# A change to a kernel

A Trainium2 kernel in raw Bass. Each change is traced through the code before it is run; then its result is given, and at the end why.

## The inputs

From the reference program:

~~~python
kernel_name = 'mk_gnn_preln_d4_gnn_r32_772ee2'
~~~

The reference program's inputs, by name, type and shape:

~~~text
x: float32 [3125, 96]
src: int32 [53125]
dst: int32 [53125]
edge_attr_4: float32 [53125, 4]
L0_gnn_W_in: float32 [96, 96]
L0_gnn_b_in: float32 [96]
L0_gnn_gcn_W: float32 [3, 96, 96]
L0_gnn_gcn_b: float32 [3, 96]
L0_gnn_W_out: float32 [96, 96]
L0_gnn_b_out: float32 [96]
L1_gnn_W_node: float32 [96, 96]
L1_gnn_b_node: float32 [96]
L1_gnn_g_node: float32 [96]
L1_gnn_beta_node: float32 [96]
L1_gnn_W_edge: float32 [4, 96]
L1_gnn_b_edge: float32 [96]
L1_gnn_g_edge: float32 [96]
L1_gnn_beta_edge: float32 [96]
L1_gnn_W_msg: float32 [288, 96]
L1_gnn_b_msg: float32 [96]
L1_gnn_g_msg: float32 [96]
L1_gnn_beta_msg: float32 [96]
L2_gnn_W: float32 [96, 96]
L2_gnn_att_src: float32 [96]
L2_gnn_att_dst: float32 [96]
L2_gnn_bias: float32 [96]
L3_gnn_Wl: float32 [96, 96]
L3_gnn_bl: float32 [96]
L3_gnn_Wr: float32 [96, 96]
L3_gnn_gamma: float32 [96]
L3_gnn_beta: float32 [96]
~~~

## The kernel

This version passes the check below. Parts that the changes do not touch are left out, as marked.

~~~python
import concourse.bass as bass
import numpy as np
from concourse import mybir
from contextlib import ExitStack
DT = mybir.dt
ALU = mybir.AluOpType
ACT = mybir.ActivationFunctionType
AX = mybir.AxisListType
N, E, D, DE = 3125, 53125, 96, 4
P = 125
B = N // P
T = E // P
W = 20
NWIN = -(-N // W)
NPAD = N + 1
U = 12
S = -(-(T + NWIN - 1) // U) * U
BANKS = 6
PER_WAIT = 4
REGS = U + U // PER_WAIT
HOTS = 16
RC, RR = 5, T // 5
ROUND = 12582912.0
G = 5
NG = B // G
STAT_GROUPS = [(i * 2000, 4, 500) for i in range(26)] + [(52000, 3, 375)]
STAT_AT = {l * 7 * B + 8 + 16 * i: 9 * l + i for l in range(3) for i in range(9)}
PB = [(b * 500, min(500, N - b * 500)) for b in range(7)]
DST = PB[-1:] + PB[:-1]
NCH = T // G
# ... lines 31 to 38 stand in the diff
BN_EPS = 1e-5
WEIGHT_BOUND = 1.0e30
STEPS = [(k, i) for k in range(len(DST)) for i in range(B)]
LEAD = 8
SLOTS = 6
ESLOTS = 3
NEG_SLOPE, SOFTMAX_EPS = 0.2, 1e-16
EXPONENT = 0x7F800000
LN_SCALE = 4096.0
def build_program(nc, x, dst_tiles, src_tiles, dst_lanes, dst_runs, src_runs, src_last_steps, edge_attr_T, weights_T,
                  weights_msg_edge, edge_W, edge_cols, bias_rows, out):
    fp32, fp16, bf16, i32, i16, u32 = DT.float32, DT.float16, DT.bfloat16, DT.int32, DT.int16, DT.uint32
    ctx = ExitStack()
    with ctx:
        def sb(name, shape, dt):
            return ctx.enter_context(nc.sbuf_tensor(name, shape, dt))
        def sem(name):
            return ctx.enter_context(nc.semaphore(name))
        def carver(region):
            at = [0]
            def take(lanes, words):
                piece = region[0:lanes, at[0]:at[0] + words]
                at[0] += words
                assert at[0] <= region.shape[1], at[0]
                return piece
# ... lines 64 to 68 left out
        CT_dram = nc.dram_tensor("lent_counts", [P, B - LENT, N], fp16).ap()
        F_runs = F_dram.rearrange("(p j) c -> p j c", p=P)
        S_runs = S_dram.rearrange("(p j) c -> p j c", p=P)
        CT = sb("counts_T", [P, B, NPAD], fp16)
        CT_words = CT[:, :, :].rearrange("p b n -> p (b n)").bitcast(fp32)
        NWORDS = B * NPAD // 2
        CT_own = [CT[:, :, :].rearrange("p b n -> p (b n)")[:, 0:(B - 1) * (NPAD + P)].rearrange("p (b w) -> p b w", b=B - 1)[:, :, 0:P],
# ... lines 76 to 78 left out
        AR = sb("arena", [128, 9125], fp32)
# ... lines 80 to 84 left out
        node_id = sb("node_id", [P, B], fp32)
# ... lines 86 to 89 left out
        row_of = sb("row_of", [P, 2, B], i32)
        bn_rows = sb("bn_rows", [P, 2, D], fp32)
        W3 = sb("W3", [D, D], fp32)
        eW = sb("eW", [96 + DE + 1, D], fp32)
# ... lines 94 to 96 left out
        take = carver(CT_words[:, NWORDS - SETUP:NWORDS])
        rows = take(1, 8 * T).rearrange("p (r t) -> p r t", r=8)
        rows_i = take(1, 2 * T).bitcast(i32).rearrange("p (r t) -> p r t", r=2)
        cols = take(RR, 3 * RC).rearrange("p (r c) -> p r c", r=3)
        e_dst = take(RR, RC * P).bitcast(i32)
        e_src = take(RR, RC * P).bitcast(i32)
        f_q, f_r = take(RR, RC * P), take(RR, RC * P)
        sel = take(RR, RC * S // 2).bitcast(fp16).rearrange("p (c s) -> p c s", c=RC)
        sel_a = take(RR, S // 2).bitcast(fp16)
        tq = take(RR, 4 * RC * P // 2 ).bitcast(fp16).rearrange("p (q c i) -> p q c i", q=4, c=RC)
        wrow = take(P, S)
        trow = take(P, S)
        take = carver(AR)
# ... lines 110 to 112 left out
        slot_table = take(1, S // U * REGS).bitcast(i32).rearrange("p (g r) -> p g r", r=REGS)
        steps_upto = take(1, 2 * P).bitcast(i32)
# ... lines 115 to 117 left out
        run_ring = take(P, 2 * T).bitcast(i32).rearrange("p (r t) -> p r t", r=2)
        node_edge, counted = take(P, 2 * B), take(P, 2 * B)
        run_last = take(P, 1).bitcast(i32)
        ones_b = take(P, 1).bitcast(bf16)[:, 0:1]
        wlast, wdiv = below_words[0:1, 0:S], below_words[0:1, S:2 * S]
        wsign = [below_words[0:P, 2 * S:3 * S], below_words[0:P, 4 * S:5 * S]]
        iota_w = below_words[:, 3 * S:3 * S + B * W // 2].bitcast(i16)
        upto_col = counted[:, 2 * B - 2:2 * B]
        hotsL = below_words[:, 3 * S + B * W // 2:3 * S + B * W // 2 + HOTS * 64]
        onehotL = hotsL.bitcast(bf16).rearrange("p (r k) -> p r k", r=HOTS)[:, :, 0:P]
        X_words = X[:, :, :].rearrange("p b c -> p (b c)")
        onehotR = [half[:, r * (B * W // 2):(r + 1) * (B * W // 2)].bitcast(fp16) for half in (hotsR, X_words) for r in range(HOTS // 2)]
        def hot(s):
            return (s - (S - HOTS // 2)) % HOTS
        iota_n = X[:, :, :].rearrange("p b c -> p (b c)").bitcast(i16)[:, 0:3126]
        take = carver(AR)
        take(P, 4 * G * P)
        squares = take(P, G * P)
        SO, Dr = (take(P, 2 * G * D).rearrange("p (s k c) -> p s k c", s=2, k=G) for _ in range(2))
        same = take(P, T)
        QB = take(P, 2 * G * D).rearrange("p (s k c) -> p s k c", s=2, k=G)
        take(P, 4 * G)
        Z = take(P, 4 * G * D).rearrange("p (s k c) -> p s k c", s=4, k=G)
        dst_last = take(P, 1).bitcast(i32)
# ... lines 142 to 148 stand in the diff
                                               *range(5150, 5150 + 10 * P, P)]]
# ... lines 150 to 164 stand in the diff
        acc = take(P, 500)
        att = take(P, SLOTS * 500).rearrange("p (s n) -> p s n", s=SLOTS)
        dst_rows = take(P, 4 * 500).rearrange("p (s r n) -> p s r n", s=2, r=2)
        OX = take(P, 4 * D).rearrange("p (c d) -> p c d", c=4)
        outF = take(D + 1, 500)
        a_src_abs, a_src_lin, a_src_key = take(P, B), take(P, B), take(P, B)
        ends = take(P, 2)
        span, inv_span = take(P, 1), take(P, 1)
        cmax, dst_lin, dst_abs = (take(P, B) for _ in range(3))
        deg = sb("deg", [P, B], fp32)
        valid = sb("valid", [P, B], fp32)
        a_src, a_dst = valid[:, :], dinv[:, :]
        dst_first = sb("dst_first", [P, 1], i32)
        H = AR[0:P, 0:2400].rearrange("p (b c) -> p b c", c=D)
        SPL = AR[0:P, 2400:4800].bitcast(fp16).rearrange("p (s b c) -> p s b c", s=2, c=D)
        take = carver(AR[:, 4800:6000])
        top_spread = take(P, P)
        maxima = take(P, len(PB))
        top, half_scale, unscale = take(P, 1), take(P, 1), take(P, 1)
        dinv_unscaled = take(P, B)
        spare = take(P, 2 * 500)
        attr = spare[0:96 + DE + 1, :].rearrange("p (s w) -> p s w", s=2)
        tcol = spare[0:D, 0:D + 1]
        Y = AR[0:P, 2400:4800].rearrange("p (b c) -> p b c", c=D)
        TB = AR[0:D + 1, 6000:9125]
        TMP = [AR[0:P, 6000 + n0:6000 + n0 + nn // P * D].rearrange("p (b c) -> p b c", c=D) for n0, nn in PB]
        PS = ctx.enter_context(nc.psum_tensor("PS", [128, 4096], fp32))
# ... lines 192 to 199 left out
        gathered = PS[0:D, 3072:3572]
        slots = [PS[0:P, 512 * k:512 * k + B * W] for k in range(BANKS)]
        PSO = [PS[0:D + 1, 512 * k:512 * k + 512] for k in range(2)]
        EXPS = [PS[0:P, 512 * k:512 * k + 512] for k in range(2, 5)]
        side = PS[0:P, 2560:3072]
        lin_row, abs_row = PS[0:P, 3072:3584], PS[0:P, 3584:4096]
        PSA = lin_row.rearrange("p (c n) -> p c n", c=4)
        outT = abs_row.rearrange("p (c n) -> p c n", c=4)
        att_w = sem("att_w")
        ends_ready, ends_psum = sem("ends_ready"), sem("ends_psum")
        att_cols, max_step, acc_T, terms_ready, row_psum, row_sbuf = (
            sem("att_cols"), sem("max_step"), sem("acc_T"), sem("terms_ready"), sem("row_psum"), sem("row_sbuf"))
        abs_done, att_added, exp_done, w_done, att_psum = (
            sem("abs_done"), sem("att_added"), sem("exp_done"), sem("w_done"), sem("att_psum"))
        out_sbuf, out_T, out_read = sem("out_sbuf"), sem("out_T"), sem("out_read")
        ox_ready, tanh_done = sem("ox_ready"), sem("tanh_done")
        d_zero = [sem(f"d_zero{k}") for k in range(5)]
        zeros_set = sem("zeros_set")
        ct_done, ct_stored, ct_back = sem("ct_done"), sem("ct_stored"), sem("ct_back")
        split_p, src_loaded, src_read = sem("split_p"), sem("src_loaded"), sem("src_read")
        last_rows = sem("last_rows")
        src_hots, src_hots_used, by_pe_ready, y_free = (
            sem("src_hots"), sem("src_hots_used"), sem("by_pe_ready"), sem("y_free"))
        attr_ones, sq_read, sq_total = sem("attr_ones"), sem("sq_read"), sem("sq_total")
# ... lines 224 to 231 stand in the diff
        pq_ready, p_stored, q_stored, q_first, d_scattered = (
            sem("pq_ready"), sem("p_stored"), sem("q_stored"), sem("q_first"), sem("d_scattered"))
        pre_psum, pre_relu, src_in, z_ready, q_step, s_step, y_done, sq_done, sq_summed, rpart_psum = (
            sem("pre_psum"), sem("pre_relu"), sem("src_in"), sem("z_ready"), sem("q_step"), sem("s_step"), sem("y_done"),
            sem("sq_done"), sem("sq_summed"), sem("rpart_psum"))
        last_idx, last_here, tails_hot, lanes_iota = sem("last_idx"), sem("last_here"), sem("tails_hot"), sem("lanes_iota")
        ld_dst, ld_last, node_part_done, layer_done = sem("ld_dst"), sem("ld_last"), sem("node_part_done"), sem("layer_done")
        def reach(eng, s, v):
            if not isinstance(v, int) or v > 0:
                eng.wait_ge(s, v)
        def chunks(eng, body):
            for c in range(5):
                body(0, c)
            with eng.Fori(0, (NCH - 9) // 4) as it:
                for c in range(5, 9):
                    body(it, c)
            for c in range(5, 9):
                body((NCH - 9) // 4, c)
        def ring(it, c, n):
            return c % n, it * (4 // n) + c // n
        def gathers_upto(it, c):
            slot, used = ring(it, c, 4)
            if isinstance(it, int) and it == 0 and c < BY_PE:
                return 16 * G * (used + 1)
            return used * (16 * (G - 1)) + 16 * (G - 1) + (32 if slot == 0 else 16)
        def share_at(it, c):
# ... lines 258 to 263 stand in the diff
        pool_consts = sem("pool_consts")
        dve_chain = sem("dve_chain")
        step_rows, step_cols, tile_tables, step_tables, step_tables_used = (
            sem("step_rows"), sem("step_cols"), sem("tile_tables"), sem("step_tables"), sem("step_tables_used"))
        runs_below, runs_below_sum, run_rows_known, runs_counted = (
            sem("runs_below"), sem("runs_below_sum"), sem("run_rows_known"), sem("runs_counted"))
        run_rows_here = [sem(f"run_rows_here{k}") for k in range(2)]
        upto_cols, win_tables, win_iota, hots_zero = sem("upto_cols"), sem("win_tables"), sem("win_iota"), sem("hots_zero")
        onehots, step_counts, window_out, slot_free = sem("onehots"), sem("step_counts"), sem("window_out"), sem("slot_free")
        h_ready, hT_psum, hT_sbuf = sem("h_ready"), sem("hT_psum"), sem("hT_sbuf")
        prod_psum, prod_used = sem("prod_psum"), sem("prod_used")
        top_ready = sem("top_ready")
        split_ready, agg_psum, agg_sbuf = sem("split_ready"), sem("agg_psum"), sem("agg_sbuf")
        var_ready, std_ready = sem("var_ready"), sem("std_ready")
        y_ready, bn_sum = sem("y_ready"), sem("bn_sum")
        tb_ones = sem("tb_ones")
        out_ready, stored = sem("out_ready"), sem("stored")
        block = ctx.enter_context(nc.Block())
        @block.sync
        def _(sp):
            sp.dma_start(rows_i[:, 0, :], dst_lanes[0:1, :]).then_inc(ld_rows, 16)
            sp.dma_start(rows_i[:, 1, :], dst_lanes[P - 1:P, :]).then_inc(ld_rows, 16)
            sp.dma_start(e_dst.rearrange("p (c i) -> p c i", c=RC), dst_tiles.rearrange("(c r) i -> r c i", c=RC)).then_inc(ld_edges, 16)
            sp.dma_start(e_src.rearrange("p (c i) -> p c i", c=RC), src_tiles.rearrange("(c r) i -> r c i", c=RC)).then_inc(ld_edges, 16)
            with nc.allow_non_contiguous_dma(reason="the last dst of each run"):
                sp.dma_start(run_last, dst_runs[:, T - 1:T]).then_inc(ld_edges, 16)
# ... lines 290 to 295 left out
            for t in range(4):
                sp.dma_start(eW[32 * t:32 * t + DE + 1, :], edge_W).then_inc(ld_e, 16)
# ... lines 298 to 300 left out
            sp.dma_start(X[:, :, :], x.rearrange("(b p) c -> p b c", p=P)).then_inc(ld_x, 16)
            sp.wait_ge(zeros_set, 1)
            sp.wait_ge(attr_ones, 1)
            sp.wait_ge(ct_done, 1)
            sp.dma_start(CT_dram, CT_lent).then_inc(ct_stored, 16)
            for i, (e0, tiles, n) in enumerate(STAT_GROUPS):
                if i >= 2:
                    sp.wait_ge(stat_pre, 4 * (i - 1))
                for t in range(tiles):
                    sp.dma_start(attr[32 * t:32 * t + DE, i % 2, 0:n], edge_attr_T[:, e0 + t * n:e0 + t * n + n]).then_inc(ld_attr[i % 2], 16)
                if i < ZERO_GROUPS:
                    for t in range(5):
                        reach(sp, d_zero[t], 16 * i)
                        w0 = (5 * i + t) * ZW
                        sp.dma_start(F_dram.rearrange("(p j) c -> p (j c)", p=P)[:, w0:w0 + ZW], zeros[:, :]).then_inc(d_zero[t], 16)
            sp.wait_ge(layer_done, 1)
            for k in range(3):
                sp.dma_start(WT[0:D, k, :], weights_T[8 + k]).then_inc(ld_w, 16)
            sp.dma_start(WT[D:D + 1, 0:3, :], bias_rows[8:11].rearrange("(o k) c -> o k c", o=1)).then_inc(ld_w, 16)
            for k in range(4):
                sp.dma_start(ROWS[:, k, :], bias_rows[14 + k:15 + k, :].to_broadcast([P, D])).then_inc(ld_p, 16)
            sp.dma_start(dst_sb, dst_runs).then_inc(ld_dst, 16)
            sp.wait_ge(pq_ready, 1)
# ... lines 324 to 344 stand in the diff
                    with nc.allow_non_contiguous_dma(reason="the last dst of each run"):
                        sp.dma_start(dst_last, dst_runs[:, T - 1:T]).then_inc(ld_last, 16)
                reach(sp, z_ready, i - 1)
                sp.dma_start(Dr[:, slot, :, :], F_runs[:, bass.ds(i * G, G), :]).then_inc(ld_d[slot], 16)
            def store(it, c):
                i = it * 4 + c
                sp.wait_ge(s_step, i * G + G)
                sp.dma_start(S_runs[:, bass.ds(i * G, G), :], SO[:, c % 2, :, :]).then_inc(st_s[c % 2], 16)
            def load_src(g):
# ... lines 354 to 368 stand in the diff
            store((NCH - 9) // 4, 7)
            store((NCH - 9) // 4, 8)
            sp.wait_ge(src_hots_used, GROUPS * B)
            sp.wait_ge(rpart_psum, NCH)
            sp.dma_start(CT_lent, CT_dram).then_inc(ct_back, 16)
            sp.wait_ge(layer_done, 2)
            for k, row in enumerate((18, 19, 20, 9)):
                sp.dma_start(ROWS[:, k, :], bias_rows[row:row + 1, :].to_broadcast([P, D])).then_inc(ld_p, 16)
            sp.wait_ge(layer_done, 3)
            for k in range(2):
                sp.dma_start(ROWS[:, k, :], bias_rows[21 + k:22 + k, :].to_broadcast([P, D])).then_inc(ld_p, 16)
            for g in range(NG):
                sp.wait_ge(out_ready, g + 1)
                sp.dma_start(out.rearrange("(b p) c -> p b c", p=P)[:, G * g:G * g + G, :], X[:, G * g:G * g + G, :]
                             ).then_inc(stored, 16)
            sp.wait_ge(stored, 16 * NG)
        @block.gpsimd
        def _(pool):
            pool.iota(iota_s, pattern=[[1, S]], base=0, channel_multiplier=0).then_inc(pool_consts, 1)
            pool.iota(iota_n, pattern=[[1, 3126]], base=0, channel_multiplier=0).then_inc(pool_consts, 1)
            pool.iota(node_id[:, :], pattern=[[P, B]], base=0, channel_multiplier=1,
                      allow_small_or_imprecise_dtypes=True).then_inc(pool_consts, 1)
            pool.memset(ident[:, :], 0.0).then_inc(pool_consts, 1)
            pool.memset(ones[:, :], 1.0).then_inc(pool_consts, 1)
            pool.memset(ones_b, 1.0).then_inc(pool_consts, 1)
            pool.wait_ge(pool_consts, 6)
            pool.affine_select(out=ident[:, :], in_=ident[:, :], compare_op=ALU.not_equal, fill=1.0,
# ... lines 396 to 403 left out
            pool.iota(iota_w, pattern=[[1, B * W]], base=0, channel_multiplier=0).then_inc(win_iota, 1)
            pool.wait_ge(run_rows_known, 1)
            pool.memset(zeros[:, :], 0.0).then_inc(zeros_set, 1)
            pool.wait_ge(win_tables, 2)
            for q in range(2):
                for b in range(B):
                    n = q * B + b
                    if n >= 2:
                        pool.wait_ge(runs_counted, n - 1)
                    pool.indirect_dma_start(out=run_ring[:, n % 2, :], out_offset=None, in_=dst_runs,
                                            in_offset=bass.IndirectOffsetOnAxis(ap=row_of[:, q, b:b + 1].bitcast(u32), axis=0)
                                            ).then_inc(run_rows_here[n % 2], 16)
            pool.wait_ge(pq_ready, 1)
            for k in range(5):
                pool.wait_ge(d_zero[k], 16 * ZERO_GROUPS)
            for b in range(B):
                pool.indirect_dma_start(out=F_dram, out_offset=bass.IndirectOffsetOnAxis(ap=row_of[:, 0, b:b + 1].bitcast(u32), axis=0),
                                        in_=H[:, b, :], in_offset=None, bounds_check=E - 1, oob_is_err=False
                                        ).then_inc(d_scattered, 16)
            pool.wait_ge(q_stored, 16)
            pool.wait_ge(q_step, 1)
            pool.indirect_dma_start(out=QB[:, 0, 0, :], out_offset=None, in_=Q_dram,
# ... lines 426 to 439 stand in the diff
                      allow_small_or_imprecise_dtypes=True).then_inc(lanes_iota, 1)
            for k in range(2):
                pool.wait_ge(st_s[k], 16 * (NCH // 2 + (k == 0)))
            pool.wait_ge(last_idx, 1)
            for b in range(B):
                pool.indirect_dma_start(out=H[:, b, :], out_offset=None, in_=S_dram,
                                        in_offset=bass.IndirectOffsetOnAxis(ap=row_of[:, 1, b:b + 1].bitcast(u32), axis=0)
                                        ).then_inc(last_here, 16)
            for j, (k, i) in enumerate(STEPS):
                nn = DST[k][1]
                v = att[:, j % SLOTS, 0:nn]
                if i == 0:
                    pool.wait_ge(row_sbuf, 2 * k + 2)
                pool.wait_ge(abs_done, j + 1)
                pool.tensor_tensor(v, v, dst_rows[:, k % 2, 0, 0:nn], ALU.add).then_inc(att_added, 1)
        @block.vector
        def _(dve):
            chain = [0]
            def link(ins):
                chain[0] += 1
                ins.then_inc(dve_chain, 1)
                dve.wait_ge(dve_chain, chain[0])
# ... lines 462 to 467 left out
            floor_div(r_w1[:, T - 1:T], rows_i[:, 1, T - 1:T], W)
            link(dve.tensor_tensor(r_d[:, 0:T - 1], r_w0[:, 1:T], r_w0[:, 0:T - 1], ALU.subtract))
            link(dve.tensor_tensor(r_d[:, T - 1:T], r_w1[:, T - 1:T], r_w0[:, T - 1:T], ALU.subtract))
# ... lines 471 to 474 left out
            link(dve.tensor_tensor(r_o, r_o, iota_s[0:1, 0:T], ALU.add))
            link(dve.memset(r_next, 30000.0))
            link(dve.tensor_copy(r_next[:, 0:T - 1], r_o[:, 1:T]))
# ... lines 478 to 501 left out
            link(dve.tensor_scalar(node_edge[:, 0:B], node_id[:, :], 0.5, None, ALU.add))
            link(dve.tensor_scalar(node_edge[:, B:2 * B], node_id[:, :], 0.5, None, ALU.subtract))
# ... lines 504 to 526 left out
            for s in range(S):
# ... lines 528 to 530 left out
                dve.tensor_scalar(onehotL[:, r, :], iota_w[:, 0:P], keyL[:, s:s + 1], None, ALU.is_equal)
                dve.tensor_scalar(onehotR[r], iota_w[:, :], keyR[:, s:s + 1], None, ALU.is_equal).then_inc(onehots, 1)
            dve.wait_ge(runs_counted, 2 * B)
            link(dve.tensor_scalar(counted, counted, 0.5, 0.5 * T, ALU.mult, ALU.add))
            link(dve.scalar_tensor_tensor(upto_pos[:, :, :], upto_pos[:, :, :], float(T),
# ... lines 536 to 582 left out
            def find_scale():
# ... lines 584 to 590 left out
                link(dve.tensor_scalar(top.bitcast(i32), top.bitcast(i32), EXPONENT, None, ALU.bitwise_and))
# ... lines 592 to 595 left out
            def split(scale, scaled_first):
                reach(dve, agg_psum, len(PB) * n_split[0])
# ... lines 598 to 663 left out
            def relu_to_y(bl, ps, g):
                dve.tensor_scalar(NF[:, bl, :], ps, 0.0, None, ALU.max).then_inc(prod_used, 1)
# ... lines 666 to 692 left out
            dve.memset(ea, 1.0).then_inc(ea_ones, 1)
            dve.wait_ge(ld_dst, 16)
            link(dve.tensor_copy(dst_first[:, :], dst_sb[:, 0:1]))
            dve.tensor_tensor(same[:, 1:T], dst_sb[:, 1:T], dst_sb[:, 0:T - 1], ALU.is_equal).then_inc(q_step, 1)
# ... lines 697 to 702 left out
            floor_div(lnm[:, :], upto_pos[:, 0, :], T)
            link(dve.tensor_scalar(lnm[:, :], lnm[:, :], -float(T), None, ALU.mult))
# ... lines 705 to 709 left out
            dve.engine_nop().then_inc(pq_ready, 1)
            products(copy_to(Y))
            dve.engine_nop().then_inc(pq_ready, 1)
# ... lines 713 to 715 left out
            dve.engine_nop().then_inc(pq_ready, 1)
            dve.wait_ge(prod_psum, n_prod[0] + 1)
            dve.tensor_reduce(top, PO[n_prod[0] % 2][0:P, 0, 0:P], AX.X, ALU.max).then_inc(prod_used, 1)
            n_prod[0] += 1
            dve.wait_ge(prod_used, n_prod[0])
            link(dve.tensor_scalar(top, top, 1.0e-30, None, ALU.max))
            link(dve.tensor_scalar(top.bitcast(i32), top.bitcast(i32), EXPONENT, None, ALU.bitwise_and))
            link(dve.tensor_scalar(p_scales[:, 1:2], top, 2.0 ** -14, None, ALU.mult))
            link(dve.reciprocal(p_scales[:, 0:1], p_scales[:, 1:2]))
            link(dve.tensor_scalar(PH[:, 0, :, :], Y, p_scales[:, 0:1], None, ALU.mult))
            link(dve.scalar_tensor_tensor(PH[:, 1, :, :], Y, p_scales[:, 0:1], PH[:, 0, :, :], ALU.mult, ALU.subtract))
            dve.engine_nop().then_inc(split_p, 1)
            dve.wait_ge(ld_p, 16 * 8)
            dve.wait_ge(p_stored, 16)
            def squares_summed():
                dve.wait_ge(std_ready, n_chain[0] + 1)
                dve.engine_nop().then_inc(y_free, 1)
            batch_norm(NF, Y, ROWS[:, 0:1, :], ROWS[:, 1:2, :],
                       use=lambda bl: link(dve.tensor_tensor(X[:, bl, :], X[:, bl, :], NF[:, bl, :], ALU.add)),
                       then=squares_summed)
            dve.engine_nop().then_inc(node_part_done, 1)
            def hots_of(g, q):
# ... lines 738 to 748 stand in the diff
                    dve.wait_ge(q_first, 16)
                    return
                prev = QB[:, slot, k - 1, :] if k else QB[:, 1 - slot, G - 1, :]
                dve.wait_ge(q_step, i * G + k)
                dve.scalar_tensor_tensor(QB[:, slot, k, :], prev, same[:, bass.ds(i * G + k, 1)], Dr[:, slot, k, :],
                                         ALU.mult, ALU.add).then_inc(q_step, 1)
            def step_s(it, c, k):
                (slot, used), i, y = ring(it, c, 2), it * 4 + c, Z[:, c % 4, k, :]
                if k == 0:
                    dve.wait_ge(y_done, i + 1)
                    reach(dve, st_s[slot], used * 16)
                if isinstance(i, int) and i + k == 0:
                    dve.tensor_copy(SO[:, 0, 0, :], y).then_inc(s_step, 1)
                    return
                prev = SO[:, slot, k - 1, :] if k else SO[:, 1 - slot, G - 1, :]
                dve.wait_ge(s_step, i * G + k)
                dve.scalar_tensor_tensor(SO[:, slot, k, :], prev, same[:, bass.ds(i * G + k, 1)], y,
                                         ALU.mult, ALU.add).then_inc(s_step, 1)
            def add_squares(it, c):
                i = it * 4 + c
                dve.wait_ge(sq_done, i + 1)
                if isinstance(i, int) and i == 0:
# ... lines 771 to 774 left out
            def edge_step(it, c):
                (slot, used), i, z = ring(it, c, 4), it * 4 + c, Z[:, c % 4, :, :]
# ... lines 777 to 780 left out
                if isinstance(i, int) and i < BY_PE:
                    dve.wait_ge(rows_here[slot], gathers_upto(it, c))
                    dve.tensor_tensor(z, psR[c % 2], z, ALU.add).then_inc(src_in, 1)
                else:
                    dve.tensor_copy(z[:, G - 1, :], psR[c % 2][:, G - 1, :]).then_inc(last_rows, 1)
                    dve.wait_ge(rows_here[slot], gathers_upto(it, c))
                    dve.tensor_tensor(z[:, 0:G - 1, :], psR[c % 2][:, 0:G - 1, :], z[:, 0:G - 1, :], ALU.add).then_inc(src_in, 1)
                    dve.wait_ge(last_rows, i - (BY_PE - 1))
                dve.wait_ge(ld_d[c % 2], ring(it, c, 2)[1] * 16 + 16)
# ... lines 790 to 799 left out
            for k in range(G):
                step_s((NCH - 9) // 4, 8, k)
            add_squares((NCH - 9) // 4, 8)
            mean, scale = bn_rows[:, 0, :], bn_rows[:, 1, :]
            dve.wait_ge(s_step, T)
# ... lines 805 to 809 left out
            link(dve.tensor_scalar(lnv[:, :], node_id[:, :], node_id[:, 0:1], None, ALU.subtract))
            link(dve.tensor_scalar(lnv[:, :], lnv[:, :], lnm[:, 0:1], -1.0, ALU.subtract, ALU.mult))
            dve.wait_ge(st_s[1], 16 * (NCH // 2))
            for b in range(B):
                dve.tensor_scalar(tail_hot[b], iota_f, lnv[:, b:b + 1], None, ALU.is_equal).then_inc(tails_hot, 1)
# ... lines 815 to 865 left out
            def greatest(j):
# ... lines 867 to 869 left out
                reach(dve, max_step, j)
# ... lines 871 to 873 left out
                if i == B - 1:
                    reach(dve, acc_T, k)
# ... lines 876 to 946 left out
        def _(pe):
# ... lines 948 to 980 left out
            for g in range(S // U):
                _, regs = nc.values_load_multi_w_load_instructions(
                    slot_table[0:1, g, :], engines=[mybir.EngineType.PE], min_val=0, max_val=512 * (BANKS - 1),
                    skip_runtime_bounds_check_because="remainders by the number of banks, times a bank, and windows clamped to the last")
                for j in range(U):
# ... lines 986 to 990 left out
                    pe.matmul(PS[0:P, bass.ds(regs[j], B * W)], onehotL[:, hot(s), :], onehotR[hot(s)], start=False, stop=True,
# ... lines 992 to 1019 left out
            def feature_matmuls(i):
                _, tiles, n = STAT_GROUPS[i]
                pe.wait_ge(ld_attr[i % 2], 64 * (i // 2) + 16 * tiles)
                reach(pe, stat_sums, i)
                for t in range(tiles):
                    pe.matmul(psF[t][:, 0:n], eW[32 * t:32 * t + DE + 1, :], attr[32 * t:32 * t + DE + 1, i % 2, 0:n],
                              start=True, stop=True).then_inc(stat_pre, 1)
            def edge_sums(w, layer=None):
                done = len(PB) * n_agg[0]
                n_agg[0] += 1
                def src_block(k, b, first=False, final=False):
                    n0, nn = PB[k]
                    for s in range(2):
                        last = pe.matmul(PS[0:D, 512 * (k % 2):512 * (k % 2) + nn],
                                         SPL[:, s, b, :] if isinstance(b, int) else SPL[:, s, bass.ds(b, 1), :].rearrange("p o c -> p (o c)"),
                                         CT[:, b, n0:n0 + nn] if isinstance(b, int) else CT[:, bass.ds(b, 1), n0:n0 + nn].rearrange("p o n -> p (o n)"),
                                         start=first and s == 0, stop=final and s == 1)
                    return last
                def product(k):
                    n0, nn = PB[k]
                    pe.wait_ge(agg_sbuf, done + k + 1)
                    reach(pe, prod_used, n_prod[0] - 1)
# ... lines 1042 to 1046 left out
                for k in range(len(PB)):
                    reach(pe, agg_sbuf, done + k - 1)
# ... lines 1049 to 1065 left out
            for l in range(3):
                pe.wait_ge(top_ready, l + 1)
                reach(pe, prod_used, n_prod[0] - 1)
                pe.matmul(POA[n_prod[0] % 2][0:P, 0, 0:P], top_spread, ident[:, :], start=True, stop=True).then_inc(prod_psum, 1)
                n_prod[0] += 1
                edge_sums(1 + l, l)
            transposes()
            pe.wait_ge(stat_sums, len(STAT_GROUPS))
            products(4, D)
            pe.wait_ge(edge_const, 1)
            pe.matmul(PS[0:D + 1, 0:D], tcol, W3[:, :], start=True, stop=True).then_inc(edge_const_psum, 1)
            transposes(grouped=True)
            pe.wait_ge(tb_ones, 2)
            products(7, D + 1)
            products(6, D)
            products(5, D + 1)
            pe.wait_ge(top_ready, 4)
            pe.wait_ge(prod_used, n_prod[0] - 1)
            pe.matmul(PO[n_prod[0] % 2][0:P, 0, 0:P], top_spread, ident[:, :], start=True, stop=True).then_inc(prod_psum, 1)
            n_prod[0] += 1
            n_bn = [0]
            def sums_over_lanes(*rows):
                for r in rows:
                    n_bn[0] += 1
                    pe.wait_ge(y_ready, n_bn[0])
                    pe.matmul(PS[0:P, 0:D], ones[:, :], bn_rows[:, r, :], start=True, stop=True).then_inc(bn_sum, 1)
# ... lines 1092 to 1098 stand in the diff
                    last = pe.matmul(psE[:, k, :], eW[0:DE + 1, :], ea[:, slot, k * P:(k + 1) * P], start=True, stop=True)
                last.then_inc(pre_psum, 1)
            def edge_step(it, c):
                i = it * 4 + c
                pe.wait_ge(pre_relu, i + 1)
                reach(pe, src_in, i - 1)
                joined = not isinstance(i, int) or i >= BY_PE
                for k in range(G):
                    last = pe.matmul(psR[c % 2][:, k, :], RE[:, c % 2, k * P:(k + 1) * P], W3[:, :],
                                     start=True, stop=not (joined and k == G - 1))
                if joined:
                    pe.wait_ge(by_pe_ready, it + 1)
                    last = pe.matmul(psR[c % 2][:, G - 1, :], by_pe[:, (c - BY_PE) * P:(c - BY_PE + 1) * P], ident[0:D, 0:D],
                                     start=False, stop=True)
                last.then_inc(rpart_psum, 1)
                if before(it, c + 1):
                    pre(it, c + 1)
                share = share_at(it, c)
                if share is not None:
                    gather_share(*share)
            def gather_share(g, q):
                if q == 0:
                    pe.wait_ge(split_p, 1)
# ... lines 1122 to 1129 stand in the diff
            pe.wait_ge(sq_summed, NCH)
            pe.matmul(msg_sq, ones[:, :], sq_acc, start=True, stop=True).then_inc(sq_total, 1)
            pe.wait_ge(s_step, T)
            pe.wait_ge(sq_read, 1)
            for g in range(NG):
                pe.wait_ge(tails_hot, G * (g + 1))
                if g >= 2:
                    pe.wait_ge(prod_used, n_prod[0] - 1)
                for k in range(G):
                    last = pe.matmul(PO[n_prod[0] % 2][0:P, k, 0:D], tail_hot[g * G + k], SO[:, 0, G - 1, :], start=True, stop=True)
                last.then_inc(prod_psum, 1)
                n_prod[0] += 1
            sums_over_lanes(0)
            transposes(grouped=True)
            pe.wait_ge(ld_w, 208)
            pe.wait_ge(att_w, 1)
            products(0, D, more=ecols[:, 0:2])
            pe.wait_ge(prod_used, n_prod[0])
            def transposed_max(k):
                pe.wait_ge(max_step, B * (k + 1))
                reach(pe, row_sbuf, 2 * k)
                for c in range(DST[k][1] // P):
                    last = pe.transpose(PSA[:, c, 0:P], acc[:, c * P:(c + 1) * P], ident[:, :])
# ... lines 1153 to 1155 left out
            def dst_terms_rows(k):
                n0, nn = DST[k]
                reach(pe, out_read, k - 1)
# ... lines 1159 to 1163 left out
            def out_transposed(k):
                pe.wait_ge(out_sbuf, k + 1)
                reach(pe, row_sbuf, 2 * min(k + 2, len(DST)))
# ... lines 1167 to 1175 left out
            for j, (k, i) in enumerate(STEPS):
                nn = DST[k][1]
                if i == 0:
                    reach(pe, out_sbuf, k - 1)
# ... lines 1180 to 1195 left out
        def _(act):
# ... lines 1197 to 1211 left out
            def feature_sums(i):
                _, tiles, n = STAT_GROUPS[i]
# ... lines 1214 to 1244 left out
            for w in range(NWIN):
                if w % 8 == 0:
                    n = min(8, NWIN - 1 - w)
                    _, upto = nc.values_load_multi_w_load_instructions(
# ... lines 1249 to 1279 left out
            def features(it, c):
                i = it * 4 + c
                act.wait_ge(pre_psum, i + 1)
                reach(act, rpart_psum, i - 1)
                act.activation(RE[:, c % 2, :].rearrange("p (k n) -> p k n", k=G), psE, ACT.Relu).then_inc(pre_relu, 1)
            def edge_step(it, c):
                i, y = it * 4 + c, Z[:, c % 4, :, :].rearrange("p k c -> p (k c)")
                if before(it, c + 1):
                    features(it, c + 1)
                share = share_at(it, c)
                if share is not None and share[1] == 3:
                    g = share[0]
                    act.wait_ge(src_hots_used, g * B + B)
                    act.wait_ge(rpart_psum, i + 1)
                    act.activation(by_pe, gathered, ACT.Copy, scale=p_scales[0:D, 1:2]).then_inc(by_pe_ready, 1)
# ... lines 1295 to 1297 left out
                reach(act, sq_summed, i)
# ... lines 1299 to 1306 left out
            def rows_to_sbuf(k):
                nn = DST[k][1]
                reach(act, att_added, B * (k - 1))
# ... lines 1310 to 1312 left out
            def magnitudes(j):
# ... lines 1314 to 1317 left out
                reach(act, att_psum, j + 1 - SLOTS)
                act.activation(att[:, j % SLOTS, 0:nn], dst_rows[:, k % 2, 1, 0:nn], ACT.Abs, bias=a_src_abs[:, i:i + 1]
                               ).then_inc(abs_done, 1)
            def exponent(j):
# ... lines 1322 to 1324 left out
                reach(act, w_done, j + 1 - ESLOTS)
                act.activation(EXPS[j % ESLOTS][:, 0:nn], att[:, j % SLOTS, 0:nn], ACT.Exp, bias=a_src_lin[:, i:i + 1]
                               ).then_inc(exp_done, 1)
            def out_to_sbuf(k):
                nn = DST[k][1]
                act.wait_ge(att_psum, B * (k + 1))
                reach(act, out_T, k)
# ... lines 1332 to 1346 left out
                if k and i == 7:
                    out_to_sbuf(k - 1)
                if k and i == 13:
                    tanh_of(k - 1)
            out_to_sbuf(len(DST) - 1)
            tanh_of(len(DST) - 1)
            root(lnv[:, :])
            transposes()
            n_prod[0] += NG
            agg_out()
            n_prod[0] += len(PB)
            root(bn_rows[:, 1:2, :])
def layout(i):
    def c(a):
        return np.ascontiguousarray(a)
    zeros = np.zeros(D, np.float32)
    gcn = "L0_gnn_gcn_"
    weights = [i["L0_gnn_W_in"].T, *(i[gcn + "W"][k].T for k in range(3)), i["L0_gnn_W_out"].T, i["L1_gnn_W_node"],
               i["L1_gnn_W_msg"][0:D], i["L1_gnn_W_msg"][D:2 * D], i["L2_gnn_W"], i["L3_gnn_Wr"].T, i["L3_gnn_Wl"].T]
    rows = [i["L0_gnn_b_in"], zeros, zeros, zeros, i["L0_gnn_b_out"], i["L1_gnn_b_node"], zeros, i["L1_gnn_b_msg"],
            zeros, i["L3_gnn_bl"], zeros, *i[gcn + "b"],
            *(i["L1_gnn_" + k] for k in ("g_node", "beta_node", "g_msg", "beta_msg")),
            *(i["L2_gnn_" + k] for k in ("att_src", "att_dst", "bias")), i["L3_gnn_gamma"], i["L3_gnn_beta"]]
# ... lines 1370 to 1376 stand in the diff
                edge_cols=c(np.stack([i["L1_gnn_g_edge"], i["L1_gnn_beta_edge"]], 1)), bias_rows=c(np.stack(rows)))
def kernel(**inputs):
    import concourse.bacc as bacc
    from concourse.bass_utils import run_bass_kernel_spmd
    arrays = layout({name: np.asarray(a) for name, a in inputs.items()})
    nc = bacc.Bacc("TRN2", target_bir_lowering=False, num_devices=1)
    tensors = {name: nc.dram_tensor(name, a.shape, mybir.dt.from_np(a.dtype), kind="ExternalInput").ap()
               for name, a in arrays.items()}
    out = nc.dram_tensor("out", (N, D), mybir.dt.float32, kind="ExternalOutput").ap()
    build_program(nc, **tensors, out=out)
    return run_bass_kernel_spmd(nc, [arrays], core_ids=[0]).results[0]["out"]
~~~

## The check

Each version is built for the chip and then run in the instruction-level simulator with its race detector on. The run must end, and the outputs must be finite and agree with the reference within bounds. A version can fail by a data race, a semaphore race, a deadlock, NaN or inf, wrong values, a read of memory that it has not written, or a refusal by the build. The simulator fills memory that was never written with NaN and refuses most reads of bytes that still belong to an earlier tile.

## Change 1, to the kernel above

~~~diff
--- before.py
+++ after.py
@@ -31,8 +31,8 @@
 BY_PE = 5
 GROUPS = (NCH - BY_PE) // 4
 SHARES = ((0, 7), (7, 13), (13, 19), (19, B))
-HOT_RING = 5
-LENT = 20
+HOT_SLOTS = 14
+LENT = 19
 ZW = 340
 ZERO_GROUPS = T * D // ZW // 5
 LN_EPS = 1e-5
@@ -142,7 +142,6 @@
         iota_f = squares[:, 500:500 + P]
         Y2 = squares[:, 0:G * D]
         sq_acc = take(P, G * D)
-        src_idx = take(P, 4 * G).bitcast(i32).rearrange("p (s k) -> p s k", s=4)
         msq = same[:, 0:D]
         dst_sb = QB[:, :, :, :].rearrange("p s k c -> p (s k c)")[:, 0:T].bitcast(i32)
         tail_hot = [AR[0:P, w:w + P] for w in [*range(2400, 2400 + 4 * P, P), *range(3605, 3605 + 11 * P, P),
@@ -150,15 +149,15 @@
         TAILS = AR[0:P, 6450:8850].rearrange("p (b c) -> p b c", c=D)
         CT_lent = CT[:, LENT:B, 0:N]
         take = carver(CT_words[:, LENT * NPAD // 2:])
-        ea = take(DE + 1, 2 * G * P).rearrange("p (s w) -> p s w", s=2)
+        ea = take(DE + 1, 4 * G * P).rearrange("p (s w) -> p s w", s=4)
         RE = take(D, 2 * G * P).rearrange("p (s w) -> p s w", s=2)
         PH = take(P, B * D).bitcast(fp16).rearrange("p (s b c) -> p s b c", s=2, c=D)
-        node_words = CT_words[:, LENT * NPAD // 2 + 4 * G * P + B * D:][:, 0:B * D]
-        src_hot = take(P, HOT_RING * 250).bitcast(fp16).rearrange("p (r n) -> p r n", r=HOT_RING)
+        src_idx = take(P, T).bitcast(i32)
+        NF = CT_words[:, NWORDS - B * D:].rearrange("p (b c) -> p b c", c=D)
+        by_pe = take(D, 500)
         src_32 = take(P, 500).bitcast(i32)
         src_16 = take(P, 250).bitcast(i16)
-        by_pe = take(D, 500)
-        NF = node_words.rearrange("p (b c) -> p b c", c=D)
+        src_hot = [w.bitcast(fp16) for w in [AR[0:P, 250 * r:250 * r + 250] for r in range(HOT_SLOTS - 4)] + [take(P, 250) for _ in range(4)]]
         p_scales = sb("p_scales", [P, 2], fp32)
         take = carver(AR)
         HS = take(P, B * (D + 1)).rearrange("p (b c) -> p b c", b=B)
@@ -224,8 +223,8 @@
         ld_attr = [sem(f"ld_attr{k}") for k in range(2)]
         ea_ones, stat_pre, feat_here, stat_sums = sem("ea_ones"), sem("stat_pre"), sem("feat_here"), sem("stat_sums")
         edge_shift, edge_const, edge_const_psum, ld_e = sem("edge_shift"), sem("edge_const"), sem("edge_const_psum"), sem("ld_e")
-        ld_ea = [sem(f"ld_ea{k}") for k in range(2)]
-        ld_idx = [sem(f"ld_idx{k}") for k in range(4)]
+        ld_ea = [sem(f"ld_ea{k}") for k in range(4)]
+        ld_idx = sem("ld_idx")
         ld_d = [sem(f"ld_d{k}") for k in range(2)]
         st_s = [sem(f"st_s{k}") for k in range(2)]
         rows_here = [sem(f"rows_here{k}") for k in range(4)]
@@ -258,6 +257,8 @@
             if isinstance(it, int):
                 return (0, c - 1) if it == 0 and 1 <= c < BY_PE else None
             return it + 1, c - BY_PE
+        def hot_slot(q, b):
+            return b - SHARES[q][0] + q % 2 * (HOT_SLOTS // 2)
         def before(it, c, end=NCH):
             return not isinstance(it, int) or 4 * it + c < end
         ld_edges, ld_rows, ld_w, ld_x, ld_p = sem("ld_edges"), sem("ld_rows"), sem("ld_w"), sem("ld_x"), sem("ld_p")
@@ -324,21 +325,14 @@
             sp.dma_start(Q_dram.rearrange("(b p) c -> p b c", p=P), H).then_inc(q_stored, 16)
             sp.wait_ge(pq_ready, 2)
             sp.dma_start(P_dram.rearrange("(b p) c -> p b c", p=P), Y).then_inc(p_stored, 16)
-            def load_idx(it, c):
-                slot, used = ring(it, c, 4)
-                i = it * 4 + c
-                if not (isinstance(i, int) and i < 4):
-                    sp.wait_ge(rows_here[slot], gathers_upto(it, c - 4) if isinstance(i, int) and i < 2 * BY_PE else
-                               gathers_upto(it, c) - 16 * (G - 1))
-                sp.dma_start(src_idx[:, slot, :], src_runs[:, bass.ds((it * 4 + c) * G, G)]).then_inc(ld_idx[slot], 16)
-            sp.wait_ge(pq_ready, 3)
-            for c in range(4):
-                load_idx(0, c)
             sp.wait_ge(ea_ones, 1)
-            def load_attr_and_dst(it, c):
+            sp.dma_start(src_idx, src_runs).then_inc(ld_idx, 16)
+            def load_attr(it, c):
+                (slot, used), i = ring(it, c, 4), it * 4 + c
+                reach(sp, pre_psum, i - 3)
+                sp.dma_start(ea[0:DE, slot, :], edge_attr_T[:, bass.ds(i * (G * P), G * P)]).then_inc(ld_ea[slot], 16)
+            def load_dst(it, c):
                 slot, i = c % 2, it * 4 + c
-                reach(sp, pre_psum, i - 1)
-                sp.dma_start(ea[0:DE, slot, :], edge_attr_T[:, bass.ds(i * (G * P), G * P)]).then_inc(ld_ea[slot], 16)
                 if isinstance(i, int) and i == 0:
                     sp.wait_ge(y_free, 1)
                     sp.wait_ge(d_scattered, 16 * B)
@@ -354,15 +348,19 @@
                 reach(sp, src_read, g)
                 sp.dma_start(src_32, src_last_steps[:, bass.ds(g * (4 * P) + BY_PE * P, 4 * P)].to_broadcast([P, 4 * P])).then_inc(src_loaded, 16)
             def traffic(it, c):
-                if not isinstance(it, int) and c == BY_PE:
-                    load_src(it + 1)
-                if c and before(it, c + 3):
-                    load_idx(it, c + 3)
+                if before(it, c + 3):
+                    load_attr(it, c + 3)
                 if before(it, c + 1):
-                    load_attr_and_dst(it, c + 1)
+                    load_dst(it, c + 1)
+                if c == BY_PE + 2 and not isinstance(it, int):
+                    load_src(it + 2)
+                if c == BY_PE - 1:
+                    load_src(1)
                 if c >= 2:
                     store(it, c - 2)
-            load_attr_and_dst(0, 0)
+            for c in range(3):
+                load_attr(0, c)
+            load_dst(0, 0)
             sp.wait_ge(node_part_done, 1)
             load_src(0)
             chunks(sp, traffic)
@@ -426,14 +424,14 @@
                                     in_offset=bass.IndirectOffsetOnAxis(ap=dst_first[:, :].bitcast(u32), axis=0)).then_inc(q_first, 16)
             pool.wait_ge(p_stored, 16)
             pool.wait_ge(pq_ready, 3)
+            pool.wait_ge(ld_idx, 16)
             for i in range(NCH):
-                slot, used = i % 4, i // 4
-                pool.wait_ge(ld_idx[slot], used * 16 + 16)
+                slot = i % 4
                 reach(pool, s_step, (i - 3) * G)
                 reach(pool, sq_done, i - 3)
                 for k in range(G if i < BY_PE else G - 1):
                     pool.indirect_dma_start(out=Z[:, slot, k, :], out_offset=None, in_=P_dram,
-                                            in_offset=bass.IndirectOffsetOnAxis(ap=src_idx[:, slot, k:k + 1].bitcast(u32), axis=0)
+                                            in_offset=bass.IndirectOffsetOnAxis(ap=src_idx[:, i * G + k:i * G + k + 1].bitcast(u32), axis=0)
                                             ).then_inc(rows_here[slot], 16)
             pool.wait_ge(sq_summed, NCH)
             pool.iota(iota_f, pattern=[[1, P]], base=0, channel_multiplier=0,
@@ -738,11 +736,14 @@
                 if q == 0:
                     dve.wait_ge(src_loaded, g * 16 + 16)
                     reach(dve, src_hots, g * B)
+                    if isinstance(g, int):
+                        dve.wait_ge(d_scattered, 16 * B)
                     dve.tensor_copy(src_16, src_32).then_inc(src_read, 1)
                     dve.wait_ge(src_read, g + 1)
-                for b in range(*SHARES[q]):
-                    reach(dve, src_hots_used, g * B + (b + 1 - HOT_RING))
-                    dve.tensor_scalar(src_hot[:, b % HOT_RING, :], src_16, node_id[:, b:b + 1], None, ALU.is_equal).then_inc(src_hots, 1)
+                b0, b1 = SHARES[q]
+                reach(dve, src_hots_used, g * B + (SHARES[q - 1][0] if q else SHARES[3][0] - B))
+                for b in range(b0, b1):
+                    dve.tensor_scalar(src_hot[hot_slot(q, b)], src_16, node_id[:, b:b + 1], None, ALU.is_equal).then_inc(src_hots, 1)
             def step_q(it, c, k):
                 slot, i = c % 2, it * 4 + c
                 if isinstance(i, int) and i + k == 0:
@@ -1092,7 +1093,7 @@
             sums_over_lanes(0, 1)
             pe.wait_ge(prod_used, n_prod[0])
             def pre(it, c):
-                (slot, used), i = ring(it, c, 2), it * 4 + c
+                (slot, used), i = ring(it, c, 4), it * 4 + c
                 pe.wait_ge(ld_ea[slot], used * 16 + 16)
                 reach(pe, pre_relu, i)
                 for k in range(G):
@@ -1122,8 +1123,8 @@
                     reach(pe, by_pe_ready, g)
                 for b in range(*SHARES[q]):
                     pe.wait_ge(src_hots, g * B + (b + 1))
-                    pe.matmul(gathered, PH[:, 0, b, :], src_hot[:, b % HOT_RING, :], start=b == 0, stop=False)
-                    pe.matmul(gathered, PH[:, 1, b, :], src_hot[:, b % HOT_RING, :], start=False, stop=b == B - 1).then_inc(src_hots_used, 1)
+                    pe.matmul(gathered, PH[:, 0, b, :], src_hot[hot_slot(q, b)], start=b == 0, stop=False)
+                    pe.matmul(gathered, PH[:, 1, b, :], src_hot[hot_slot(q, b)], start=False, stop=b == B - 1).then_inc(src_hots_used, 1)
             pe.wait_ge(y_free, 1)
             pre(0, 0)
             chunks(pe, edge_step)
@@ -1370,7 +1371,7 @@
     return dict(x=c(i["x"]), dst_tiles=c(i["dst"].reshape(T, P)), src_tiles=c(i["src"].reshape(T, P)),
                 dst_lanes=c(i["dst"].reshape(T, P).T), dst_runs=c(i["dst"].reshape(P, T)),
                 src_runs=c(i["src"].reshape(P, T)),
-                src_last_steps=c(i["src"].reshape(P, T).T[G - 1::G].reshape(1, NCH * P)),
+                src_last_steps=c(i["src"].reshape(P, T).T[G - 1::G].reshape(1, NCH * P)[:, np.r_[0:NCH * P, 0:4 * P]]),
                 edge_attr_T=c(i["edge_attr_4"].reshape(P, T, DE).transpose(2, 1, 0).reshape(DE, E)),
                 weights_T=c(np.stack(weights)), weights_msg_edge=c(i["L1_gnn_W_msg"][2 * D:]),
                 edge_W=c(np.concatenate([i["L1_gnn_W_edge"], i["L1_gnn_b_edge"][None]])),
~~~

### Trace

1. Hunks in order.
 - HOT_RING 5 becomes HOT_SLOTS 14, and LENT goes from 20 to 19 (CT_lent, CT_dram and the carver base follow).
 - src_idx leaves the arena.
 - The lent region is recarved: ea 4 slots, src_idx [P, T], NF at the end, by_pe, src_32, src_16. src_hot is 10 pieces of AR plus 4 carved.
 - ld_ea has four semaphores and ld_idx has one.
 - hot_slot(q, b) is new.
 - Sync queue: one src_idx load, load_attr three steps ahead, load_dst, and load_src moved earlier with indices up to it + 2.
 - Pool: one wait on ld_idx, static columns of src_idx.
 - Vector: wait on d_scattered, one reuse wait per share.
 - PE: ea ring of 4, new hot slots.
 - Host: src_last_steps gains 4*P columns.

2. Space. The lent base is 19*1563 = 29697 words and NWORDS is 39075, so 9378 remain. ea is 0..2500, RE ..3750, PH ..6150, src_idx ..6575, by_pe ..7075, src_32 ..7575, src_16 ..7825, four hots ..8825. This fits. NF begins at 36675 - 29697 = 6978, so it overlaps by_pe, src_32, src_16 and the four hots, but not PH or src_idx. The sync queue issues `load_src(0)` after `sp.wait_ge(node_part_done, 1)`, and by_pe and the hots follow from that load, so NF is dead by then.

3. Do the ten arena slots (words 0..2500) hit live data? H is words 0..2400 and the start of Y is 2400..2500. H is read by the F_dram scatters and the Q_dram store. `dve.wait_ge(d_scattered, 16 * B)` closes the scatters for g = 0. The store is closed by `dve.wait_ge(q_first, 16)` in step_q, since Pool issues that gather after `q_stored`; the call order of step_q and the shares is in left-out lines, but group 0's first share falls at c = 1, after step 0, whose result needs Q. Y's store is covered by `dve.wait_ge(p_stored, 16)`. Squares start at 2500, so slot 9 (2250..2500) stops short of them.

4. Later writers of 0..2500 are Pool's gathers into H and tail_hot[0] at 2400. Pool waits `sq_summed` NCH and both st_s; steps 81..84 need by_pe of group 19, which Activation writes only after src_hots_used 500. The reads are over.

5. Hot slots. Shares hold 7, 6, 6, 6: q0 slots 0..6, q1 7..12, q2 0..5, q3 7..12. Reuse waits: q0 needs g*25 - 6 (previous group through share 2), q1 needs g*25, q2 needs g*25 + 7, q3 needs g*25 + 13. Each is exactly the end of the share last using that half. For g = 0, q0 and q1 give -6 and 0, skipped by reach. PE consumed those shares two steps earlier, so no cycle forms. Both PE lines use the same hot_slot as the writer.

6. ea ring. load_attr(0, 0..2), then c + 3. Step i waits pre_psum >= i - 3, which means step i - 4, the slot's former user, is done. First trips: i = 3 waits 0, i = 4 waits 1. Middle: it = 10, c = 6 loads 49. Last: it = 18, c = 8 loads 83, it = 19, c = 5 loads 84. PE's ring(it, c, 4) gives used = it + c//4, the right multiple of 16. Only one load per semaphore is in flight.

7. src_idx. The removed waits were per-slot ld_idx and rows_here, and `sp.wait_ge(pq_ready, 3)`; the table is now never overwritten while in use. Its load follows `ea_ones`; the wait that frees the lent CT slices before ea is memset is in left-out lines. Pool waits 16 before reading. Pool's final read of it precedes the restore, because store(19, 8) waits s_step 425, which needs all gathered rows of step 84. Columns i*G + k reach 423, inside T.

8. src_32 loads. load_src(0) precedes the loop, load_src(1) is at c = 4 and waits src_read 1, given by Vector at c = 1. In the loop, c = 7 issues load_src(it + 2), waiting src_read it + 2, which Vector gives at c = 5 of the same trip. The sync queue has already issued stores through step 4 of that trip's numbering, while Vector's `edge_step` at c = 5 needs only store 2. No deadlock. Group 1's consumer waits 32 and finds it.

9. Last trip: it = 18 gives load_src(20). Its columns are 20*500 + 625 = 10625 to 11125. The host array is now 10625 + 500 = 11125 wide, so it is in bounds. But the shares run only to g = it + 1 = 19, so the largest wait on src_loaded is 19*16 + 16 = 320. Load 20 takes the semaphore to 336, and no printed line waits for that.

10. Does anything else cover load 20 before its bytes are reused? After the loop the same queue runs `sp.wait_ge(src_hots_used, GROUPS * B)`, `sp.wait_ge(rpart_psum, NCH)`, then `sp.dma_start(CT_lent, CT_dram)`. src_32 is at region words 7075..7575, which is inside slice 19 + 4 = 23 (words 6252..7815), well below its pad column. CT_lent is slices 19..24, so the restore writes every byte of src_32. The waits concern PE work on group 19 and earlier; the stores wait on s_step. None counts load 20's own increment of `src_loaded`.

11. Could the shared queue order the two writes? The Trainium skill's DMA page says that two DMAs through the same engine are not ordered in their writes, and that only the full completion count establishes landing. Load 20 is issued at step 79 and the restore after step 84, so there is plenty of time, but time is no order. Before the change the final load was group 19, whose count Vector awaited before src_hots, and PE's src_hots_used carried that to the restore. This write-after-write pair is new. If load 20 landed late, source indices would sit in the count table of slice 23.

12. Weighing. Slots, spaces, rings and bounds close. The one open pair is the padded, never-awaited load into src_32 against the CT restore. Values would probably stay right because of the time gap. The forecast is a data race report; the doubt is whether the detector treats DMAs of one queue as ordered.

Verdict before the run: it fails with a data race (chance of passing: 35 in 100).

### Result

The version failed with a semaphore race.

~~~text
SemaphoreRace: The program ends on core 0 but no engine of the core is ordered after these semaphore increments. Wait for each on core 0 before the program ends (a plain Pool drain also waits for Pool's own DMAs):
  semaphore $129 src_loaded: SP (I-595) (incremented it to 336)
~~~

## Trying a fix

Steps 9 to 11 found this fault. The message's `src_loaded` at 336 is 21 times 16, the count of load 20, which `load_src(it + 2)` issues at it = 18. Vector waits for 320 at most. The sync queue must wait for 336 before the restore.

~~~diff
--- before.py
+++ after.py
@@ -368,4 +368,5 @@
             store((NCH - 9) // 4, 8)
             sp.wait_ge(src_hots_used, GROUPS * B)
+            sp.wait_ge(src_loaded, 16 * (GROUPS + 1))
             sp.wait_ge(rpart_psum, NCH)
             sp.dma_start(CT_lent, CT_dram).then_inc(ct_back, 16)
~~~

GROUPS is 20, so the new wait asks for 336, which loads 0 to 20 supply exactly. It orders both the last increment and its write to `src_32` before the restore and the end. Load 20 needs only `src_read` 20, given by group 19, so no deadlock forms. The remaining risk is a second fault, in the arena slots or in left-out lines, that the end-of-program report hid. Chance of passing: 88 in 100.

The patched version passed the check.

The run confirms that the added wait for 336 closes the report and that the check finds no second fault behind it; the patched version was not run on a chip. The patch cures the fault: the load's increment and its write to `src_32` both come before the restore. It gives up no part of the change. The surplus load still runs; keeping `load_src` out of the trip it = 18 would remove it.

## Why change 1 failed

The deciding rule comes from the message: some engine must be ordered after each DMA's semaphore increment before the program ends. Before the change the loads matched the groups, so Vector's wait for group 19 covered the last one, and `src_hots_used` carried that order to the restore.

The Trainium skill's DMA page says that two DMAs on one queue may finish their writes out of order. Issue order alone would therefore allow source indices to end up in the count table. The message does not report this pair, and the outcome is not run. The same page also says that a completion increment lands after every earlier write of its DMA engine, so later awaited DMAs on the same engines may order the write on a chip.

The trace in hindsight. Step 12 went wrong. Step 9 had already found the cause, with the correct 320 against 336. Step 10 then followed the bytes, and step 12 concluded "The forecast is a data race report". It assumed that the checker would report the pair on `src_32`, and never asked what it makes of an increment that no engine is ordered after. The message shows that the final `sp.wait_ge(stored, 16 * NG)`, on another semaphore, does not cover load 20's increment here, so the counter fails by itself, without a report of the memory pair.

Steps 10 and 11 rightly found that no wait counts load 20 and that a shared queue alone does not order the two writes. The wait in the patched version orders them. The recounted figures of steps 2, 5 and 6 hold.

To carry over. When a prefetch is moved earlier and its input padded so that the loop can issue one load too many, compare the semaphore's final value with the largest wait on it. Either leave out the surplus DMA, or see that some engine is ordered after its completion before the program ends, and that any reuse of its destination bytes is ordered after it too.
